# A change to a kernel

A Trainium2 kernel in raw Bass for eight cores. Each change is traced through the code before it is run; then its result is given, and at the end why.

## The inputs

The reference program's inputs, by name, type and shape, before any split over the cores:

~~~text
L0_attn_a_x: float32 [8, 2048, 1024]
L0_attn_a_Wq: float32 [1024, 1024]
L0_attn_a_Wk: float32 [1024, 1024]
L0_attn_a_Wv: float32 [1024, 1024]
L0_attn_b_norm1_w: float32 [1024]
L0_attn_b_Wq: float32 [1024, 1024]
L0_attn_b_Wk: float32 [1024, 1024]
L0_attn_b_Wv: float32 [1024, 1024]
L0_attn_b_beta_w: float32 [1024, 1]
L0_attn_b_beta_b: float32 [1]
L0_attn_b_Wo: float32 [1024, 1024]
L0_attn_b_alpha_logit: float32 [1024]
L0_attn_b_norm2_w: float32 [1024]
L0_attn_b_w_gate: float32 [1024, 2048]
L0_attn_b_w_up: float32 [1024, 2048]
L0_attn_b_w_down: float32 [2048, 1024]
L0_ffn_w_router: float32 [1024]
L0_ffn_W1: float32 [1024, 4096]
L0_ffn_b1: float32 [4096]
L0_ffn_W2: float32 [4096, 1024]
L0_ffn_b2: float32 [1024]
~~~

## The kernel

This version passes the check below. Parts that the changes do not touch are left out, as marked.

~~~python
import numpy as np
import ml_dtypes
from contextlib import ExitStack
import concourse.bass as bass
import concourse.mybir as mybir
from concourse.bass_utils import run_bass_kernel_spmd
F32 = mybir.dt.float32
BF16 = mybir.dt.bfloat16
I32 = mybir.dt.int32
AF = mybir.ActivationFunctionType
ALU = mybir.AluOpType
AX = mybir.AxisListType.X
BF = ml_dtypes.bfloat16
P = 128
B = 8
T = 2048
D = 1024
HID = 2048
FF = 4096
GAMMA = 0.96875
C2 = 256
# ... lines 22 to 28 stand in the diff
NSLOT = 8
NPE = 7
def build_consts():
    c = {}
    c['ident16'] = np.eye(P, dtype=np.float32).astype(BF)
    c['ident32'] = np.eye(P, dtype=np.float32)
    c['ones32'] = np.ones((P, P), dtype=np.float32)
    jj = np.arange(P)[:, None]
    ii = np.arange(P)[None, :]
    c['mask_jle'] = (jj <= ii).astype(np.float32).astype(BF)
    c['mask_gt'] = (jj > ii).astype(np.float32).astype(BF)
# ... lines 40 to 48 stand in the diff
    mean_scale = [-1.0 if bi in DVE_STATS else -32.0 for bi in range(B)]
    c['mean_scale'] = np.tile(np.array(mean_scale, dtype=np.float32), (P, 1))
    return c
SIGNALS = [
# ... lines 53 to 126 left out
    [('v0_score', 1), ('v1_score', 1)],
    [('v0_sdiag', 4), ('v1_sdiag', 4)],
# ... lines 129 to 147 stand in the diff
    [('v0_h1mm', 64), ('v1_h1mm', 64)],
    [('v0_gelu', 64), ('v1_gelu', 64)],
# ... lines 150 to 161 left out
    [('zrow', 16)],
    [('v0_ldw1', 64), ('v1_ldw1', 64)],
# ... lines 164 to 170 stand in the diff
    def __init__(self, nc, es):
        self.nc = nc
        self.es = es
    def sb(self, name, shape, dtype):
        return self.es.enter_context(self.nc.sbuf_tensor(name, list(shape), dtype))
    def ps(self, name, shape, dtype=F32):
        return self.es.enter_context(self.nc.psum_tensor(name, list(shape), dtype))
def build_nc():
    consts = build_consts()
    nc = bass.Bass('TRN2', target_bir_lowering=False)
    x_all = nc.dram_tensor('x_all', [B, T, D], F32, kind='ExternalInput').ap()
    wD = {}
    for nm, shape in [('aWq', [D, D]), ('aWk', [D, D]), ('aWv', [D, D]), ('f_router', [1, D]), ('fW1', [D, FF]), ('fb1', [P, FF // P]), ('fW2', [FF, D]), ('fb2', [1, D]), ('b_n1', [P, D // P]), ('bWq', [D, D]), ('bWk', [D, D]), ('bWv', [D, D]), ('b_betaw', [P, D // P]), ('b_betab', [1, 1]), ('bWo', [D, D]), ('b_alpha', [P, D // P]), ('b_n2', [P, D // P]), ('b_gate', [D, HID]), ('b_up', [D, HID]), ('b_down', [HID, D])]:
        wD[nm] = nc.dram_tensor(nm, shape, F32, kind='ExternalInput').ap()
    cD = {}
    for nm, arr in consts.items():
# ... lines 187 to 193 stand in the diff
    es = ExitStack()
    with es:
        b = Mem(nc, es)
        emit(b, consts, cD, wD, x_all, out, sel_dram, upd_dram, y_dram)
    return nc
def emit(b, consts, cD, wD, x_all, out, sel_dram, upd_dram, y_dram):
# ... lines 200 to 208 left out
    def sem(name):
        return handles[name]
    def at(name, count):
        return bases[name] + count
    def total(name):
        return totals[name]
    bc_reg = nc.gpsimd.alloc_register('bc_reg')
    bc2_reg = nc.gpsimd.alloc_register('bc2_reg')
    bcz_reg = nc.gpsimd.alloc_register('bcz_reg')
    x_tok = b.sb('x_tok', (P, NT * D), F32)
    cS = {}
    for nm, arr in consts.items():
        dt = BF16 if arr.dtype == BF else F32
        cS[nm] = b.sb('cs_' + nm, arr.shape, dt)
    st = {nm: b.sb('st_' + nm, (P, NT), F32) for nm in ['rstd', 'nmr', 'rstd1']}
    ag2 = b.sb('st_ag2', (P, 2 * NT), F32)
# ... lines 225 to 231 stand in the diff
    w_sel = b.sb('w_sel', (P, 8), F32)
    fb1_s = b.sb('fb1_s', (P, FF // P), F32)
# ... lines 234 to 246 left out
    m_rec, m_score, m_dot, m_a1, m_a2, m_red, m_nb, m_cum = (coef[:, k * NT:(k + 1) * NT] for k in range(8))
    arena = (nc.sbuf_base + 31) // 32 * 32
    def at_kib(name, shape, dtype, kib):
        return nc.alloc_sbuf_tensor_at(name, list(shape), dtype, offset=arena + int(kib * 1024))
# ... lines 251 to 257 left out
    dot_scrs = [[dot_scr[:, 0:D], dot_scr[:, D:2 * D]], [m_rot[0][:, :], m_rot[1][:, :]]]
    r_bcs = [at_kib('r_bc', (P, D), F32, 120), at_kib('r_bc1', (P, D), F32, 130.25)]
# ... lines 260 to 269 stand in the diff
        pa = [es_ps.enter_context(nc.psum_tensor(f'{name}_a{i}', [P, 512], F32)) for i in range(6)]
        pr = es_ps.enter_context(nc.psum_tensor(f'{name}_r', [P, 1024], F32))
        es_ps.close()
        return pa, pr
    def center_router(v, r_bc):
        v.tensor_reduce(out=m_red[:, 0:1], in_=r_bc[:, :], axis=AX, op=ALU.add)
        v.drain()
        v.tensor_scalar(out=m_red[:, 0:1], in0=m_red[:, 0:1], scalar1=-1.0 / D, scalar2=None, op0=ALU.mult)
        v.drain()
        v.tensor_scalar(out=r_bc[:, :], in0=r_bc[:, :], scalar1=m_red[:, 0:1], scalar2=None, op0=ALU.add)
        v.drain()
    def router_dot_tile(v, inv, tt, i):
        v.scalar_tensor_tensor(out=dot_scrs[inv][i % 2], in0=x_tok[:, tt * D:(tt + 1) * D], scalar=1.0, in1=r_bcs[inv][:, :],
                               op0=ALU.mult, op1=ALU.mult, accum_out=m_dot[:, tt:tt + 1])
        if i % 2 == 1:
            v.drain()
    def emit_attn_a():
# ... lines 287 to 352 left out
        def attn_a_gpsimd(g):
            g.reg_mov(bc_reg, T // 2 - 1)
            g.reg_mov(bc2_reg, T - 1)
            g.reg_mov(bcz_reg, T // 2)
            for nm in consts:
                g.dma_start(out=cS[nm][:, :], in_=cD[nm]).then_inc(sem('ld_c'), 16)
# ... lines 359 to 361 left out
            for gi in range(NGRP):
                g.wait_ge(sem('a_coef'), at('a_coef', gi + 1))
                for j in range(4):
# ... lines 365 to 369 left out
                    g.tensor_scalar(out=diag_of(n), in0=cS['ident32'][:, :], scalar1=coef[:, n:n + 1], scalar2=1.0,
                                    op0=ALU.mult, op1=ALU.mult).then_inc(sem('a_diag'), 1)
# ... lines 372 to 380 left out
            for i in range(NT - 2):
# ... lines 382 to 386 left out
                g.dma_start(out=x_tok[:, tt * D:(tt + 1) * D], in_=x_all[0, tt * P:(tt + 1) * P, :],
                            accum_op=ALU.add).then_inc(sem(f'a_xadd{i % 4}'), 16)
            g.wait_ge(sem('a_xsum'), at('a_xsum', 2))
            g.dma_start(out=mod_buf[0]['w1'][:, :].rearrange('p (k n) -> p k n', k=ND),
                        in_=wD['fW1'].rearrange('(k p) n -> p k n', p=P)[:, :, 0:D]).then_inc(sem('v0_ldw1'), 16)
            g.dma_start(out=mod_buf[0]['w2'][:, :].rearrange('p (k n) -> p k n', k=ND),
# ... lines 393 to 468 left out
        def attn_a_tensor(t):
            t.wait_ge(sem('ld_c'), at('ld_c', total('ld_c')))
            t.wait_ge(sem('a_wvdiag'), at('a_wvdiag', 1))
            for dt in range(ND):
                ii = t.matmul(qps[:, dt * P:(dt + 1) * P], lhsT=cS['ones32'][:, :], rhs=wvd[:, dt * P:(dt + 1) * P],
# ... lines 474 to 489 left out
            def own_transpose(tt):
# ... lines 491 to 493 left out
                for dt in range(ND):
                    ii = t.transpose(out=trq[:, dt * P:(dt + 1) * P], in_=ownln[:, dt * P:(dt + 1) * P],
                                     identity=cS['ident16'][:, :])
# ... lines 497 to 510 left out
            def y_transpose(tt):
# ... lines 512 to 514 left out
                for dt in range(ND):
                    ii = t.transpose(out=try_[:, dt * P:(dt + 1) * P], in_=y16[:, dt * P:(dt + 1) * P],
                                     identity=cS['ident16'][:, :])
# ... lines 518 to 547 left out
        def attn_a_vector(v):
            for dt in (0, 1, 4, 5):
                if dt % 2 == 0:
                    v.wait_ge(sem(f'a_wv{dt // 2}'), at(f'a_wv{dt // 2}', 16))
                ii = v.tensor_reduce(out=wvs_col[:, dt:dt + 1], in_=wv32[:, dt * D:(dt + 1) * D], axis=AX, op=ALU.add)
            ii.then_inc(sem('a_wvsum_v'), 1)
            def tiles(gi):
                for j in range(4):
# ... lines 556 to 561 left out
                    v.scalar_tensor_tensor(out=scr_v[:, j % 2 * D:(j % 2 + 1) * D], in0=x_tile(n), scalar=1.0, in1=wvs_bc[:, :],
                                           op0=ALU.mult, op1=ALU.mult, accum_out=dotw[:, n:n + 1])
# ... lines 564 to 570 left out
            def coefs(gi):
                c0 = 4 * gi
                v.wait_ge(sem('a_stat'), at('a_stat', gi + 1))
                v.tensor_scalar(out=inv4[:, 0:4], in0=mv[:, 2 * c0 + 1:2 * c0 + 8:2], scalar1=1e-05, scalar2=None, op0=ALU.add)
                if gi % 2 == 0:
                    tt = gi // 2
                    v.tensor_scalar(out=nmean[:, tt:tt + 1], in0=mv[:, 2 * c0:2 * c0 + 1], scalar1=-1.0, scalar2=None, op0=ALU.mult)
# ... lines 578 to 580 left out
                v.tensor_tensor(out=coef[:, c0:c0 + 4], in0=dotw[:, c0:c0 + 4], in1=inv8[:, c0:c0 + 4],
                                op=ALU.mult).then_inc(sem('a_coef'), 1)
                v.drain()
            def mean_term(tt):
                c0 = B * tt
                v.tensor_tensor(out=aw8[:, 0:B], in0=coef[:, c0:c0 + B], in1=cS['mean_scale'][:, :], op=ALU.mult)
                v.drain()
                v.scalar_tensor_tensor(out=aw8[:, B:2 * B], in0=mv[:, 2 * c0:2 * c0 + 16:2], scalar=1.0, in1=aw8[:, 0:B],
                                       op0=ALU.mult, op1=ALU.mult, accum_out=nbias[:, tt:tt + 1])
# ... lines 590 to 594 left out
            def y_finish(tt):
# ... lines 596 to 600 left out
                for h in range(2):
                    ii = v.scalar_tensor_tensor(out=y16[:, h * 512:(h + 1) * 512], in0=yps[tt % 2][:, h * 512:(h + 1) * 512],
                                                scalar=nbias[:, tt:tt + 1], in1=z_of(tt)[:, h * 512:(h + 1) * 512], op0=ALU.add, op1=ALU.add)
# ... lines 604 to 609 left out
            v.wait_ge(sem('ld_c'), at('ld_c', total('ld_c')))
            v.drain()
            for dt in range(ND):
                ii = v.tensor_scalar(out=wvd[:, dt * P:(dt + 1) * P], in0=cS['ident32'][:, :], scalar1=wvs_col[:, dt:dt + 1],
                                     scalar2=None, op0=ALU.mult)
            ii.then_inc(sem('a_wvdiag'), 1)
            v.wait_ge(sem('a_wvmm'), at('a_wvmm', 1))
            v.tensor_reduce(out=wvs_mean, in_=qps[:, :], axis=AX, op=ALU.add)
            v.drain()
            v.tensor_scalar(out=wvs_mean, in0=wvs_mean, scalar1=-1.0 / D, scalar2=None, op0=ALU.mult)
            v.drain()
            v.tensor_scalar(out=wvs_bc[:, :], in0=qps[:, :], scalar1=wvs_mean, scalar2=None, op0=ALU.add)
# ... lines 622 to 643 left out
            for c in range(ND):
                sc = s_fm[:, (c % 2) * T:(c % 2 + 1) * T]
                v.wait_ge(sem('a_mmm'), at('a_mmm', c + 1))
                v.tensor_tensor_scan(out=sc[:, 1:T], data0=decay[:, 1:T], data1=mps[c % 2][:, 1:T], initial=0.0,
                                     op0=ALU.mult, op1=ALU.add).then_inc(sem('a_scan'), 1)
# ... lines 649 to 651 left out
                for side in range(2):
                    tt = c + side * (NT // 2)
                    v.tensor_tensor(out=x_tok[:, tt * D:(tt + 1) * D], in0=x_tok[:, tt * D:(tt + 1) * D],
                                    in1=sc[:, side::2], op=ALU.mult).then_inc(sem('a_prod'), 1)
# ... lines 656 to 660 left out
            for side in range(2):
                tt = ND - 1 + side * (NT // 2)
                v.tensor_tensor(out=x_tok[:, tt * D:(tt + 1) * D], in0=x_tok[:, tt * D:(tt + 1) * D],
                                in1=x_last[:, side * D:(side + 1) * D], op=ALU.add).then_inc(sem('a_xsum'), 1)
# ... lines 665 to 672 left out
            v.tensor_scalar(out=ag2[:, 2 * NT - 2:2 * NT - 1], in0=ag2[:, 2 * NT - 2:2 * NT - 1], scalar1=1.0 / 32.0, scalar2=None, op0=ALU.mult)
# ... lines 674 to 700 left out
        for tt in (2 * j, 2 * j + 1):
            v.bn_stats(bn12[:, 12 * tt:12 * tt + 6], x_tok[:, tt * D:tt * D + 512])
            v.bn_stats(bn12[:, 12 * tt + 6:12 * tt + 12], x_tok[:, tt * D + 512:(tt + 1) * D])
    def norm_group_roots(v, g):
        v.drain()
        for tt in range(4 * g, 4 * g + 4):
# ... lines 707 to 709 left out
        v.tensor_scalar(out=ab_v8[:, 8 * g:8 * g + 4], in0=var4, scalar1=1e-05, scalar2=None, op0=ALU.add)
        v.tensor_scalar(out=ab_v8[:, 8 * g + 4:8 * g + 8], in0=var4, scalar1=1.0 + 1e-06, scalar2=1e-11, op0=ALU.mult, op1=ALU.add)
# ... lines 712 to 716 left out
    def norm_scales(v, g):
# ... lines 718 to 720 left out
        v.scalar_tensor_tensor(out=ab_nb[:, 4 * g:4 * g + 4], in0=mean4, scalar=-1.0, in1=ab_sq8[:, 8 * g:8 * g + 4],
                               op0=ALU.mult, op1=ALU.mult)
        v.tensor_copy(asc[:, 4 * g:4 * g + 4], ab_sq8[:, 8 * g + 4:8 * g + 8])
        v.scalar_tensor_tensor(out=bsc[:, 4 * g:4 * g + 4], in0=mean4, scalar=-1.0, in1=ab_sq8[:, 8 * g + 4:8 * g + 8],
                               op0=ALU.mult, op1=ALU.mult).then_inc(sem('ab_asc'), 1)
    def emit_mod(inv):
        V = f'v{inv}_'
        NQ4 = FF // D
        L = mod_buf[inv]
        xn, acc, sel_fm, sel_tok, h1q, w1, w2 = (L[k] for k in ('xn', 'acc', 'sel_fm', 'sel_tok', 'h1q', 'w1', 'w2'))
        sdg, cmp_ = L['sdg'], L['cmp']
        b2_bc = b2_bcs[inv]
# ... lines 733 to 743 stand in the diff
        selps = [es_ps.enter_context(nc.psum_tensor(V + f'selps{i}', [P, D], BF16)) for i in range(2)]
        pos = es_ps.enter_context(nc.psum_tensor(V + 'pos', [P, 512], F32))
        es_ps.close()
        es_ps = ExitStack()
        h1ps = [es_ps.enter_context(nc.psum_tensor(V + f'h1ps{i}', [P, 512], F32)) for i in range(4)]
        h2ps = [es_ps.enter_context(nc.psum_tensor(V + f'h2ps{i}', [P, 512], F32)) for i in range(4)]
# ... lines 750 to 761 stand in the diff
                            in_=wD['fW1'].rearrange('(k p) n -> p k n', p=P)[:, :, q * D:(q + 1) * D]).then_inc(sem(V + 'ldw1'), 16)
                g.wait_ge(sem(V + 'h2mm'), at(V + 'h2mm', 16 * q))
                g.dma_start(out=w2[:, :].rearrange('p (k n) -> p k n', k=ND),
# ... lines 765 to 772 left out
                if inv == 0 and q == 2:
                    g.wait_ge(sem(V + 'h2ev'), at(V + 'h2ev', 16))
# ... lines 775 to 781 stand in the diff
                        g.wait_ge(sem(V + 'xln'), at(V + 'xln', tt + 1))
                    if tt == 8:
                        g.wait_ge(sem(V + 'xln'), at(V + 'xln', NT))
                    g.indirect_dma_start(out=x_tok[:, tt * D:(tt + 1) * D], out_offset=None, in_=upd_dram.ap()[0:1 + P * min(tt + 1, 8), :],
                                         in_offset=bass.IndirectOffsetOnAxis(idx_add[:, tt:tt + 1], axis=0), bounds_check=bcz_reg,
                                         oob_is_err=True, compute_op=ALU.add).then_inc(sem(f'ab_xin{tt // 2}'), 16)
            else:
                g.wait_ge(sem(V + 'xst'), at(V + 'xst', 64))
                for rt in range(8):
                    g.wait_ge(sem(V + 'h2ev'), at(V + 'h2ev', 48 + 2 * rt + 2))
                    g.indirect_dma_start(out=out, out_offset=bass.IndirectOffsetOnAxis(idx_sel[:, rt:rt + 1], axis=0),
                                         in_=acc[:, rt * D:(rt + 1) * D], in_offset=None, bounds_check=bc2_reg, oob_is_err=True,
                                         compute_op=ALU.add).then_inc(sem(V + 'sadd'), 16)
# ... lines 795 to 805 stand in the diff
                    if rt >= 2:
                        s.wait_ge(sem(V + f'upd{rt % 2}'), at(V + f'upd{rt % 2}', 16 * (rt // 2)))
                    s.dma_start(out=upd_dram.ap()[1 + rt * P:1 + (rt + 1) * P, :], in_=acc[:, rt * D:(rt + 1) * D]).then_inc(sem(V + f'upd{rt % 2}'), 16)
# ... lines 809 to 814 stand in the diff
        @blk.vector
        def mod_vector(v):
# ... lines 817 to 819 left out
            v.tensor_scalar(out=m_rec[:, :], in0=ag2[:, 1::2], scalar1=1e-05, scalar2=None, op0=ALU.add)
# ... lines 821 to 824 left out
            v.tensor_tensor(out=m_score[:, :], in0=m_dot[:, :], in1=st['rstd'][:, :], op=ALU.mult).then_inc(sem(V + 'score'), 1)
            v.scalar_tensor_tensor(out=st['nmr'][:, :], in0=ag2[:, 0::2], scalar=mean_f, in1=st['rstd'][:, :], op0=ALU.mult, op1=ALU.mult)
            v.tensor_scalar(out=st['rstd1'][:, :], in0=st['rstd'][:, :], scalar1=1.0, scalar2=None, op0=ALU.add).then_inc(sem(V + 'nmr'), 1)
            v.drain()
            for g in range(4):
# ... lines 830 to 836 stand in the diff
                    v.wait_ge(sem(V + 'rks'), at(V + 'rks', J - 1))
                c0 = J % 2 * T
                n = T - (J + 1) * P
                ii = v.scalar_tensor_tensor(out=cmp_[:, c0:c0 + P], in0=bc[:, J * P:(J + 1) * P], scalar=m_score[:, J:J + 1],
                                            in1=cS['mask_jlt'][:, :], op0=ALU.is_le, op1=ALU.mult, accum_out=m_a2[:, J:J + 1])
                if n > 0:
                    ii = v.tensor_scalar(out=cmp_[:, c0 + P:c0 + P + n], in0=bc[:, (J + 1) * P:T], scalar1=m_score[:, J:J + 1],
                                         scalar2=None, op0=ALU.is_le, op1=ALU.add, accum_out=m_a1[:, J:J + 1])
                ii.then_inc(sem(V + 'cmp'), 1)
            def rank_finish(g):
                v.wait_ge(sem(V + 'rks'), at(V + 'rks', 4 * g + 4))
                lo, hi = 4 * g, 4 * g + 4
                cols = slice(lo, hi)
                v.tensor_tensor(out=m_nb[:, cols], in0=m_a1[:, cols], in1=m_a2[:, cols], op=ALU.add)
                for J in range(lo, hi):
                    v.tensor_reduce(out=m_red[:, J:J + 1], in_=rk[:, J:J + 16 * J + 1:16], axis=AX, op=ALU.add)
                v.drain()
                v.tensor_tensor(out=m_nb[:, cols], in0=m_nb[:, cols], in1=cS['nlater'][:, cols], op=ALU.subtract)
                v.drain()
                v.scalar_tensor_tensor(out=m_flag[:, cols], in0=m_red[:, cols], scalar=-(T // 2), in1=m_nb[:, cols], op0=ALU.add, op1=ALU.is_lt)
                v.drain()
                n = min(hi + 1, NT) - lo - 1
# ... lines 859 to 871 stand in the diff
            for J in range(NT):
# ... lines 873 to 889 stand in the diff
                q, u = divmod(m, 16)
                rt, h = divmod(u, 2)
                v.wait_ge(sem(V + 'h2mm'), at(V + 'h2mm', m + 1))
                a_ = acc[:, rt * D + h * 512:rt * D + (h + 1) * 512]
                if u == 0:
                    v.drain()
                if q == 0:
                    v.tensor_tensor(out=a_, in0=h2ps[m % 4][:, :], in1=b2_bc[:, h * 512:(h + 1) * 512],
                                    op=ALU.add).then_inc(sem(V + 'h2ev'), 1)
                else:
                    if q == 1 and h == 0:
                        v.wait_ge(sem(V + 'scl'), at(V + 'scl', rt + 1))
                    v.scalar_tensor_tensor(out=a_, in0=h2ps[m % 4][:, :], scalar=w_sel[:, rt:rt + 1], in1=a_,
                                           op0=ALU.mult, op1=ALU.add).then_inc(sem(V + 'h2ev'), 1)
# ... lines 904 to 906 left out
        def mod_scalar(s):
# ... lines 908 to 910 left out
            s.activation(out=meta_w, in_=m_score[:, :], func=AF.Sigmoid)
            s.wait_ge(sem(V + 'nmr'), at(V + 'nmr', 1))
            for tt in range(NT):
                s.activation(out=xn[:, tt * SELW:tt * SELW + D], in_=x_tok[:, tt * D:(tt + 1) * D], func=AF.Identity,
                             scale=st['rstd'][:, tt:tt + 1], bias=st['nmr'][:, tt:tt + 1]).then_inc(sem(V + 'xn'), 1)
            for tt in range(NT):
# ... lines 917 to 925 stand in the diff
                             bias=fb1_s[:, q * 8 + ft:q * 8 + ft + 1]).then_inc(sem(V + 'gelu'), 1)
                if q == 1 and u >= 8:
                    rt = u - 8
                    s.wait_ge(sem(V + 'h2ev'), at(V + 'h2ev', 2 * rt + 2))
                    s.activation(out=acc[:, rt * D:(rt + 1) * D], in_=acc[:, rt * D:(rt + 1) * D], func=AF.Identity,
                                 scale=w_sel[:, rt:rt + 1]).then_inc(sem(V + 'scl'), 1)
        @blk.tensor
        def mod_tensor(t):
# ... lines 934 to 937 left out
            for g in range(4):
                t.wait_ge(sem(V + 'sdiag'), at(V + 'sdiag', g + 1))
                t.matmul(bc[:, g * 512:(g + 1) * 512], lhsT=cS['ones32'][:, :], rhs=sdg[:, g * 512:(g + 1) * 512],
                         start=True, stop=True).then_inc(sem(V + 'bc'), 1)
            def positions(g):
                t.wait_ge(sem(V + 'flag'), at(V + 'flag', g + 1))
                t.matmul(pos[:, 4 * g:4 * g + 4], lhsT=cS['mask_jlt'][:, :], rhs=m_flag[:, 4 * g:4 * g + 4], start=True, stop=False)
                t.matmul(pos[:, 4 * g:4 * g + 4], lhsT=cS['ones32'][:, :], rhs=m_cum[:, 4 * g:4 * g + 4],
                         start=False, stop=True).then_inc(sem(V + 'pos'), 1)
            for J in range(NT):
                c0 = J % 2 * T
                t.wait_ge(sem(V + 'cmp'), at(V + 'cmp', J + 1))
                if J >= 4 and J % 4 == 0:
                    positions(J // 4 - 1)
                for I in range(J, NT):
                    ii = t.matmul(rk[:, J * 16 + I:J * 16 + I + 1], lhsT=cmp_[:, c0 + (I - J) * P:c0 + (I - J + 1) * P],
# ... lines 954 to 967 stand in the diff
                    n = 16 * q + u
                    h, ft = divmod(u, 8)
# ... lines 970 to 972 left out
                        t.wait_ge(sem(V + 'gelu'), at(V + 'gelu', n - 3))
                    for dt in range(ND):
# ... lines 975 to 980 stand in the diff
                    rt, h = divmod(u, 2)
                    if u % 8 == 0:
# ... lines 983 to 985 left out
                    for ff in range(8):
                        ii = t.matmul(h2ps[m % 4][:, :], lhsT=h1q[:, ff * D + rt * P:ff * D + (rt + 1) * P],
                                      rhs=w2[:, ff * D + h * 512:ff * D + (h + 1) * 512], start=ff == 0, stop=ff == 7)
# ... lines 989 to 992 left out
    es_mtr.enter_context(nc.psum_tensor('ab_mpad', [P, T], F32))
    mtr = [es_mtr.enter_context(nc.psum_tensor(f'ab_mtr{i}', [P, D], BF16)) for i in range(2)]
    es_mtr.close()
    def m_group_sums(v, lo, hi):
        v.drain()
        for tt in range(lo, hi):
            v.bn_aggr(ag2[:, 2 * tt:2 * tt + 2], bn12[:, 12 * tt:12 * tt + 12])
        v.drain()
        v.tensor_tensor(out=ab_ms[:, lo:hi], in0=ag2[:, 2 * lo:2 * hi:2], in1=ag2[:, 2 * lo:2 * hi:2], op=ALU.mult)
        v.drain()
        v.scalar_tensor_tensor(out=ab_ms[:, lo:hi], in0=ag2[:, 2 * lo + 1:2 * hi:2], scalar=1e-06, in1=ab_ms[:, lo:hi],
                               op0=ALU.add, op1=ALU.add)
# ... lines 1005 to 1015 left out
    def m_transpose(t, tt):
# ... lines 1017 to 1019 left out
        for dt in range(ND):
            ii = t.transpose(out=mtr[tt % 2][:, dt * P:(dt + 1) * P], in_=m_rot[tt % 2][:, dt * P:(dt + 1) * P],
                             identity=cS['ident16'][:, :])
        ii.then_inc(sem('ab_m_htr'), 1)
    def m_evict(v, tt):
        v.wait_ge(sem('ab_m_htr'), at('ab_m_htr', tt + 1))
        v.tensor_tensor(out=xfm16[:, :].rearrange('p (dt t) -> p dt t', dt=ND)[:, :, tt * P:(tt + 1) * P],
                        in0=mtr[tt % 2][:, :].rearrange('p (dt t) -> p dt t', dt=ND),
                        in1=n2w.unsqueeze(2).to_broadcast([P, ND, P]), op=ALU.mult).then_inc(sem('ab_m_hev'), 1)
    def emit_attnb():
        V = 'ab_'
# ... lines 1031 to 1063 left out
        def fm_sb(buf, sb, dt, lo=0, hi=512):
# ... lines 1065 to 1128 left out
        def attn_b_vector(v):
            def h_evict(tt):
                v.wait_ge(sem(V + 'htr'), at(V + 'htr', tt + 1))
                sb, tl = divmod(tt, 4)
                v.tensor_tensor(out=h_fm[:, sb * 4096:(sb + 1) * 4096].rearrange('p (dt t) -> p dt t', dt=ND)[:, :, tl * P:(tl + 1) * P],
                                in0=htr[tt % 2][:, :].rearrange('p (dt t) -> p dt t', dt=ND),
                                in1=n1w.unsqueeze(2).to_broadcast([P, ND, P]), op=ALU.mult).then_inc(sem(V + 'hev'), 1)
# ... lines 1136 to 1157 left out
            v.tensor_scalar(out=ab_eb[:, :], in0=ab_asig[:, :], scalar1=-1.0, scalar2=1.0, op0=ALU.mult, op1=ALU.add)
# ... lines 1159 to 1161 left out
            for c in range(ND):
                v.wait_ge(sem(V + 'vmm'), at(V + 'vmm', c + 1))
                v.tensor_tensor_scan(out=v_fm[:, c * T:(c + 1) * T], data0=ab_eb[:, c:c + 1].to_broadcast([P, T]), data1=big[c % 2][:, :],
                                     initial=0.0, op0=ALU.mult, op1=ALU.add).then_inc(sem(V + 'vscan'), 1)
            v.wait_ge(sem(V + 'wo_ld'), at(V + 'wo_ld', 16))
            for dt in range(ND):
                ii = v.tensor_scalar(out=bwo[:, dt * D:(dt + 1) * D], in0=bwo[:, dt * D:(dt + 1) * D], scalar1=ab_asig[:, dt:dt + 1],
                                     scalar2=None, op0=ALU.mult)
# ... lines 1170 to 1172 left out
            for g in range(4):
                v.wait_ge(sem(V + 'dgmm'), at(V + 'dgmm', g + 1))
                for q in range(4):
                    k = 4 * g + q
                    v.scalar_tensor_tensor(out=inv_p[:, k * P:(k + 1) * P], in0=dgram[g][:, q * P:(q + 1) * P], scalar=1.0,
                                           in1=cS['ident32'][:, :], op0=ALU.mult, op1=ALU.mult, accum_out=ab_ss[:, k:k + 1])
# ... lines 1179 to 1184 left out
            v.scalar_tensor_tensor(out=ab_negc, in0=ab_q2[:, :], scalar=-1.0, in1=ab_beta[:, :], op0=ALU.mult, op1=ALU.mult)
            v.drain()
            for k in range(NT):
                ii = v.scalar_tensor_tensor(out=inv_p[:, k * P:(k + 1) * P], in0=dgram[k // 4][:, k % 4 * P:(k % 4 + 1) * P],
                                            scalar=ab_negc[:, k:k + 1], in1=cS['mask_gt'][:, :], op0=ALU.mult, op1=ALU.mult)
            ii.then_inc(sem(V + 'P0'), 1)
            v.drain()
            for g, kind, lev in INV:
                cols = slice(g * 512, (g + 1) * 512)
                k = 6 * g + lev
                if kind == 'T':
                    v.wait_ge(sem(V + 'invT'), at(V + 'invT', g + 1))
                    v.tensor_copy(inv_pt, bank0h[:, :])
                    v.tensor_tensor(out=inv_mt[:, cols].rearrange('p (q t) -> p q t', q=4), in0=bank0h[:, :].rearrange('p (q t) -> p q t', q=4),
                                    in1=cS['ident16'][:, :].unsqueeze(1).to_broadcast([P, 4, P]), op=ALU.add).then_inc(sem(V + 'invTe'), 1)
                elif kind == 'A':
                    v.wait_ge(sem(V + 'invA'), at(V + 'invA', k))
                    ii = v.tensor_copy(inv_p[:, cols], bankA[:, :])
# ... lines 1203 to 1205 left out
                else:
                    v.wait_ge(sem(V + 'invC'), at(V + 'invC', k))
                    v.drain()
                    v.tensor_tensor(out=inv_mt[:, cols], in0=bankC[:, :], in1=inv_mt[:, cols], op=ALU.add).then_inc(sem(V + 'invCe'), 1)
# ... lines 1210 to 1527 left out
    def emit_mlp():
        V = 'ab_'
        NTB = NT // 4
        psA, psR = stage_psum('mlp')
        @blk.vector
        def mlp_vector(v):
# ... lines 1534 to 1546 left out
            for fh in range(2):
                for tb in range(NTB):
                    gidx = fh * NTB + tb
# ... lines 1550 to 1556 left out
                    for ttl in range(4):
                        v.wait_ge(sem(V + 'm_dmm'), at(V + 'm_dmm', 4 * gidx + ttl + 1))
# ... lines 1559 to 1562 left out
                        for nh in range(2):
                            src = psA[4 + ttl % 2][:, 0:512] if nh == 0 else psR[:, ttl % 2 * 512:ttl % 2 * 512 + 512]
                            v.tensor_tensor(out=x_tok[:, tt * D + nh * 512:tt * D + (nh + 1) * 512], in0=src, in1=x_tok[:, tt * D + nh * 512:tt * D + (nh + 1) * 512], op=ALU.add).then_inc(sem(V + 'm_xadd'), 1)
# ... lines 1566 to 1570 left out
        def mlp_scalar(s):
            m_group_root(s, 14, 15)
            m_normalize(s, 14)
            for fh in range(2):
                for tb in range(NTB):
                    gidx = fh * NTB + tb
# ... lines 1577 to 1586 left out
        def mlp_tensor(t):
            for fh in range(2):
                t.wait_ge(sem(V + f'wg{fh}'), at(V + f'wg{fh}', 16))
                for tb in range(NTB):
                    gidx = fh * NTB + tb
# ... lines 1592 to 1616 left out
                    for ttl in range(4):
# ... lines 1618 to 1620 left out
                        for nh in range(2):
                            dst = psA[4 + ttl % 2][:, 0:512] if nh == 0 else psR[:, ttl % 2 * 512:ttl % 2 * 512 + 512]
                            for ff in range(ND):
                                if ttl == 0 and nh == 0:
                                    t.wait_ge(sem(V + 'm_pev'), at(V + 'm_pev', gidx * ND + ff + 1))
# ... lines 1626 to 1628 left out
        def mlp_gpsimd(g):
# ... lines 1630 to 1649 left out
            for tt in range(NT):
# ... lines 1651 to 1661 left out
                g.dma_start(out=x_tok[:, tt * D:(tt + 1) * D], in_=y_dram[tt * P:(tt + 1) * P, :],
                            accum_op=ALU.add).then_inc(sem(V + f'pk{tt % 4}'), 16)
# ... lines 1664 to 1686 left out
~~~

## The check

Each version is built for the chip and then run in the instruction-level simulator with its race detector on. The run must end, and the outputs must be finite and agree with the reference within bounds. A version can fail by a data race, a semaphore race, a deadlock, NaN or inf, wrong values, a read of memory that it has not written, or a refusal by the build. The simulator fills memory that was never written with NaN and refuses most reads of bytes that still belong to an earlier tile.

## Change 1, to the kernel above

~~~diff
--- before.py
+++ after.py
@@ -22,7 +22,7 @@
 NT = T // P
 ND = D // P
 NDC = T // C2
-SELW = D + 4
+SELW = D + 2
 DVE_STATS = (0, 4)
 NGRP = 2 * NT
 NUNIT = 4 * NT
@@ -40,9 +40,15 @@
     c['mask_jlt'] = (jj < ii).astype(np.float32).astype(BF)
     c['ones16'] = np.ones((P, 1), dtype=np.float32).astype(BF)
     tok = np.arange(P)[:, None] + P * np.arange(NT)[None, :]
-    c['tokid'] = tok.astype(np.float32)
     c['nlater'] = (T - 1 - tok).astype(np.float32)
     c['tokbig'] = (2 * T + tok).astype(np.float32)
+    c['lane16'] = np.tile(np.arange(P, dtype=np.float32), (P, 1)).astype(BF)
+    perm = np.zeros((P, 32), dtype=np.float32)
+    perm[:, 0:8] = np.arange(8)
+    perm[:, 8:15] = P * np.arange(1, 8)
+    perm[:, 15:31] = P * np.arange(NT)
+    perm[:, 31] = np.arange(P)
+    c['perm'] = perm
     c['nident16'] = (-np.eye(P, dtype=np.float32)).astype(BF)
     c['eps_ln'] = np.full((P, 1), 1e-05, dtype=np.float32)
     c['eps_rms'] = np.full((P, 1), 1e-06, dtype=np.float32)
@@ -129,19 +135,25 @@
     [('v0_bc', 4), ('v1_bc', 4)],
     [('v0_cmp', 16), ('v1_cmp', 16)],
     [('v0_rks', 16), ('v1_rks', 16)],
-    [('v0_idx', 4), ('v1_idx', 4)],
+    [('v0_oneh', 16), ('v1_oneh', 16)],
+    [('v0_rowmm', 1), ('v1_rowmm', 1)],
+    [('v0_rows', 1), ('v1_rows', 1)],
     [('v0_flag', 4), ('v1_flag', 4)],
     [('v0_pos', 4), ('v1_pos', 4)],
-    [('v0_gidx', 4)],
+    [('v0_gidx', 1)],
     [('v0_xn', 16), ('v1_xn', 16)],
-    [('v0_scat0', 64), ('v1_scat0', 64)],
-    [('v0_scat1', 64), ('v1_scat1', 64)],
-    [('v0_scat2', 64), ('v1_scat2', 64)],
-    [('v0_scat3', 64), ('v1_scat3', 64)],
-    [('v0_selld0', 16), ('v1_selld0', 16)],
-    [('v0_selld1', 16), ('v1_selld1', 16)],
-    [('v0_selld2', 16), ('v1_selld2', 16)],
-    [('v0_selld3', 16), ('v1_selld3', 16)],
+    [('v0_xnst0', 64), ('v1_xnst0', 64)],
+    [('v0_xnst1', 64), ('v1_xnst1', 64)],
+    [('v0_xnst2', 64), ('v1_xnst2', 64)],
+    [('v0_xnst3', 64), ('v1_xnst3', 64)],
+    [('v0_gat0', 16), ('v1_gat0', 16)],
+    [('v0_gat1', 16), ('v1_gat1', 16)],
+    [('v0_gat2', 16), ('v1_gat2', 16)],
+    [('v0_gat3', 16), ('v1_gat3', 16)],
+    [('v0_gat4', 16), ('v1_gat4', 16)],
+    [('v0_gat5', 16), ('v1_gat5', 16)],
+    [('v0_gat6', 16), ('v1_gat6', 16)],
+    [('v0_gat7', 16), ('v1_gat7', 16)],
     [('v0_selt', 8), ('v1_selt', 8)],
     [('v0_selev', 8), ('v1_selev', 8)],
     [('v0_meta', 1), ('v1_meta', 1)],
@@ -164,7 +176,7 @@
     [('v0_ldw2', 64), ('v1_ldw2', 64)],
     [('v0_ldr', 16), ('v1_ldr', 16)],
     [('v0_ldb2', 16), ('v1_ldb2', 16)],
-    [('ld_c', 224)],
+    [('ld_c', 240)],
     [('ld_fb1', 16)],
 ]
 class Mem:
@@ -187,7 +199,7 @@
         dt = BF16 if arr.dtype == BF else F32
         cD[nm] = nc.dram_tensor('c_' + nm, list(arr.shape), dt, kind='ExternalInput').ap()
     out = nc.dram_tensor('out', [T, D], F32, kind='ExternalOutput').ap()
-    sel_dram = nc.dram_tensor('sel_dram', [T // 2, SELW // 2], F32)
+    sel_dram = nc.dram_tensor('sel_dram', [T, SELW // 2], F32)
     y_dram = nc.dram_tensor('y_dram', [T, D], F32)
     upd_dram = nc.dram_tensor('upd_dram', [T // 2 + 1, D], F32)
     cD['zrow'] = nc.dram_tensor('c_zrow', [1, D], F32, kind='ExternalInput').ap()
@@ -225,7 +237,6 @@
     yag = b.sb('yst_ag', (P, 256), F32)
     swv_tmp = b.sb('swv_tmp', (1, 1), F32)
     bt16 = b.sb('ab_bt16', (P, ND), BF16)
-    idx_tok = b.sb('idx_tok', (P, NT), I32)
     idx_add = b.sb('idx_add', (P, NT), I32)
     m_flag = b.sb('m_flag', (P, NT), BF16)
     idx_sel = b.sb('idx_sel', (P, 8), I32)
@@ -260,10 +271,13 @@
     b2_bcs = [at_kib('b2_bc', (P, D), F32, 124), at_kib('b2_bc1', (P, D), F32, 84)]
     bwk = at_kib('bwk', (P, ND * D), BF16, 100)
     bwv = at_kib('bwv', (P, ND * D), BF16, 116)
-    MOD_AT = [dict(xn=0, acc=0, sel_fm=34, w1=50, sel_tok=66, h1q=66, w2=84, sdg=100, cmp=108),
-              dict(xn=34, acc=34, sel_fm=0, w1=98, sel_tok=66.25, h1q=66.25, w2=114, sdg=16, cmp=24)]
+    MOD_AT = [dict(xn=0, acc=0, sel_fm=34, w1=50, sel_tok=100, h1q=66, w2=84, sdg=100, cmp=108),
+              dict(xn=34, acc=34, sel_fm=0, w1=98, sel_tok=16, h1q=66.25, w2=114, sdg=16, cmp=24)]
     MOD_SHAPE = dict(xn=((P, NT * SELW), BF16), acc=((P, 8 * D), F32), sel_fm=((P, ND * D), BF16), w1=((P, ND * D), BF16),
                      sel_tok=((P, 8 * SELW), BF16), h1q=((P, 8 * D), BF16), w2=((P, ND * D), BF16), sdg=((P, T), F32), cmp=((P, 2 * T), BF16))
+    for at_ in MOD_AT:
+        at_.update(onehot=at_['sdg'], rowv=at_['sdg'] + 4, prm=at_['sdg'] + 5)
+    MOD_SHAPE.update(onehot=((P, NT * P), BF16), rowv=((P, 16 * NT), BF16), prm=((P, 18 * NT), F32))
     mod_buf = [{nm: at_kib(f'm{inv}_{nm}', MOD_SHAPE[nm][0], MOD_SHAPE[nm][1], kib) for nm, kib in MOD_AT[inv].items()} for inv in range(2)]
     def stage_psum(name):
         es_ps = ExitStack()
@@ -733,11 +747,13 @@
         mean_f = -32.0 if inv == 0 else -1.0
         selv = sel_dram.ap()
         xn32 = xn.bitcast(F32)
-        xni = xn.bitcast(I32)
-        meta_w = xn32[:, :].rearrange('p (tt e) -> p tt e', tt=NT)[:, :, 513]
-        meta_i = xni[:, :].rearrange('p (tt e) -> p tt e', tt=NT)[:, :, 512]
-        sel_i = sel_tok.bitcast(I32)[:, :].rearrange('p (c e) -> p c e', c=8)[:, :, 512]
-        sel_w = sel_tok.bitcast(F32)[:, :].rearrange('p (c e) -> p c e', c=8)[:, :, 513]
+        meta_w = xn32[:, :].rearrange('p (tt e) -> p tt e', tt=NT)[:, :, 512]
+        sel32 = sel_tok.bitcast(F32)
+        sel_w = sel32[:, :].rearrange('p (c e) -> p c e', c=8)[:, :, 512]
+        onehot, rowv, prm = L['onehot'], L['rowv'], L['prm']
+        val_p, val_t = rowv[:, 0:8 * NT], rowv[:, 8 * NT:16 * NT]
+        prm_oh, prm_ge = prm[:, 0:8 * NT], prm[:, 8 * NT:15 * NT]
+        prm_pos, prm_col, prm_lane = (prm[:, (15 + k) * NT:(16 + k) * NT] for k in range(3))
         es_ps = ExitStack()
         bc = es_ps.enter_context(nc.psum_tensor(V + 'bc', [P, T], F32))
         rk = es_ps.enter_context(nc.psum_tensor(V + 'rk', [P, 512], F32))
@@ -750,12 +766,13 @@
         es_ps.close()
         @blk.gpsimd
         def mod_gpsimd(g):
-            for tt in range(NT):
-                g.wait_ge(sem(V + 'idx'), at(V + 'idx', tt // 4 + 1))
-                g.wait_ge(sem(V + 'xn'), at(V + 'xn', tt + 1))
-                g.indirect_dma_start(out=selv, out_offset=bass.IndirectOffsetOnAxis(idx_tok[:, tt:tt + 1], axis=0),
-                                     in_=xn32[:, tt * SELW // 2:(tt + 1) * SELW // 2], in_offset=None, bounds_check=bc_reg,
-                                     oob_is_err=False).then_inc(sem(V + f'scat{tt // 4}'), 16)
+            for j in range(4):
+                g.wait_ge(sem(V + f'xnst{j}'), at(V + f'xnst{j}', 64))
+            g.wait_ge(sem(V + 'rows'), at(V + 'rows', 1))
+            for c in range(8):
+                g.indirect_dma_start(out=sel32[:, c * SELW // 2:(c + 1) * SELW // 2], out_offset=None, in_=selv,
+                                     in_offset=bass.IndirectOffsetOnAxis(idx_sel[:, c:c + 1], axis=0), bounds_check=bc2_reg,
+                                     oob_is_err=True).then_inc(sem(V + f'gat{c}'), 16)
             for q in range(1, NQ4):
                 g.wait_ge(sem(V + 'h1mm'), at(V + 'h1mm', 16 * q))
                 g.dma_start(out=w1[:, :].rearrange('p (k n) -> p k n', k=ND),
@@ -775,7 +792,7 @@
                     g.dma_start(out=bwv[:, :].rearrange('p (k n) -> p k n', k=ND), in_=wD['bWv'].rearrange('(k p) n -> p k n', p=P)).then_inc(sem('ab_wv_ld'), 16)
             if inv == 0:
                 g.wait_ge(sem('zrow'), at('zrow', 16))
-                g.wait_ge(sem(V + 'gidx'), at(V + 'gidx', 4))
+                g.wait_ge(sem(V + 'gidx'), at(V + 'gidx', 1))
                 for tt in range(NT):
                     if tt < 8:
                         g.wait_ge(sem(V + f'upd{tt % 2}'), at(V + f'upd{tt % 2}', 16 * (tt // 2 + 1)))
@@ -795,11 +812,10 @@
                 g.wait_ge(sem(V + 'sadd'), at(V + 'sadd', 128))
         @blk.sync
         def mod_sync(s):
-            for j in range(4):
-                s.wait_ge(sem(V + f'scat{j}'), at(V + f'scat{j}', 64))
-            for j in range(4):
-                s.dma_start(out=sel_tok.bitcast(F32)[:, j * SELW:(j + 1) * SELW].rearrange('p (c e) -> p c e', c=2),
-                            in_=selv[2 * j * P:2 * (j + 1) * P, :].rearrange('(c p) e -> p c e', p=P)).then_inc(sem(V + f'selld{j}'), 16)
+            for tt in range(NT):
+                s.wait_ge(sem(V + 'xn'), at(V + 'xn', tt + 1))
+                s.dma_start(out=selv[tt * P:(tt + 1) * P, :],
+                            in_=xn32[:, tt * SELW // 2:(tt + 1) * SELW // 2]).then_inc(sem(V + f'xnst{tt // 4}'), 16)
             if inv == 0:
                 for rt in range(8):
                     s.wait_ge(sem(V + 'h2ev'), at(V + 'h2ev', 48 + 2 * rt + 2))
@@ -809,6 +825,8 @@
             else:
                 dv = out.rearrange('(tt p) d -> p tt d', p=P)
                 xv = x_tok[:, :].rearrange('p (tt d) -> p tt d', tt=NT)
+                for c in range(8):
+                    s.wait_ge(sem(V + f'gat{c}'), at(V + f'gat{c}', 16))
                 for j in range(4):
                     s.wait_ge(sem(V + 'xln'), at(V + 'xln', 4 * (j + 1)))
                     s.dma_start(out=dv[:, 4 * j:4 * j + 4, :], in_=xv[:, 4 * j:4 * j + 4, :]).then_inc(sem(V + 'xst'), 16)
@@ -830,7 +848,6 @@
                 v.tensor_tensor(out=sdg[:, g * 512:(g + 1) * 512].rearrange('p (q t) -> p q t', q=4),
                                 in0=cS['ident32'][:, :].unsqueeze(1).to_broadcast([P, 4, P]),
                                 in1=m_score[:, 4 * g:4 * g + 4].unsqueeze(2).to_broadcast([P, 4, P]), op=ALU.mult).then_inc(sem(V + 'sdiag'), 1)
-            v.tensor_copy(meta_i, cS['tokid'][:, :])
             def rank_step(J):
                 v.wait_ge(sem(V + 'bc'), at(V + 'bc', 4))
                 if J >= 2:
@@ -859,13 +876,31 @@
                 v.tensor_tensor_scan(out=m_cum[:, lo + 1:lo + 1 + n], data0=cS['ones32'][:, 0:n], data1=m_flag[:, lo:lo + n],
                                      initial=m_cum[:, lo:lo + 1], op0=ALU.mult, op1=ALU.add).then_inc(sem(V + 'flag'), 1)
                 v.scalar_tensor_tensor(out=m_nb[:, cols], in0=m_flag[:, cols], scalar=0.0, in1=cS['tokbig'][:, cols], op0=ALU.is_equal, op1=ALU.mult)
-            def place(g):
-                cols = slice(4 * g, 4 * g + 4)
-                v.wait_ge(sem(V + 'pos'), at(V + 'pos', g + 1))
+            def token_rows():
+                perm = cS['perm']
+                v.wait_ge(sem(V + 'pos'), at(V + 'pos', 4))
                 v.drain()
-                v.tensor_tensor(out=idx_tok[:, cols], in0=pos[:, cols], in1=m_nb[:, cols], op=ALU.add).then_inc(sem(V + 'idx'), 1)
+                v.tensor_tensor(out=prm_pos, in0=pos[:, 0:NT], in1=m_nb[:, :], op=ALU.add)
+                v.drain()
+                v.tensor_tensor(out=prm_ge.rearrange('p (t k) -> p t k', t=NT), in0=prm_pos.unsqueeze(2).to_broadcast([P, NT, 7]),
+                                in1=perm[:, 8:15].unsqueeze(1).to_broadcast([P, NT, 7]), op=ALU.is_ge)
+                v.drain()
+                v.tensor_reduce(out=prm_col, in_=prm_ge.rearrange('p (t k) -> p t k', t=NT), axis=AX, op=ALU.add)
+                v.drain()
+                v.scalar_tensor_tensor(out=prm_lane, in0=prm_col, scalar=-float(P), in1=prm_pos, op0=ALU.mult, op1=ALU.add)
+                v.tensor_tensor(out=prm_oh.rearrange('p (t k) -> p t k', t=NT), in0=prm_col.unsqueeze(2).to_broadcast([P, NT, 8]),
+                                in1=perm[:, 0:8].unsqueeze(1).to_broadcast([P, NT, 8]), op=ALU.is_equal)
+                v.drain()
+                v.tensor_scalar(out=val_p, in0=prm_oh, scalar1=perm[:, 31:32], scalar2=None, op0=ALU.mult)
+                v.tensor_tensor(out=val_t.rearrange('p (t k) -> p t k', t=NT), in0=prm_oh.rearrange('p (t k) -> p t k', t=NT),
+                                in1=perm[:, 15:31].unsqueeze(2).to_broadcast([P, NT, 8]), op=ALU.mult)
+                for tt in range(NT):
+                    v.tensor_scalar(out=onehot[:, tt * P:(tt + 1) * P], in0=cS['lane16'][:, :], scalar1=prm_lane[:, tt:tt + 1],
+                                    scalar2=None, op0=ALU.is_equal).then_inc(sem(V + 'oneh'), 1)
+                v.wait_ge(sem(V + 'rowmm'), at(V + 'rowmm', 1))
+                v.tensor_copy(idx_sel[:, :], rk[:, 256:264]).then_inc(sem(V + 'rows'), 1)
                 if inv == 0:
-                    v.scalar_tensor_tensor(out=idx_add[:, cols], in0=pos[:, cols], scalar=1.0, in1=m_flag[:, cols],
+                    v.scalar_tensor_tensor(out=idx_add[:, :], in0=pos[:, 0:NT], scalar=1.0, in1=m_flag[:, :],
                                            op0=ALU.add, op1=ALU.mult).then_inc(sem(V + 'gidx'), 1)
             v.memset(m_a1[:, NT - 1:NT], 0.0)
             v.memset(m_cum[:, 0:1], 0.0)
@@ -873,17 +908,14 @@
                 rank_step(J)
                 if J >= 4 and J % 4 == 0:
                     rank_finish(J // 4 - 1)
-                if J >= 4 and J % 4 == 1:
-                    place(J // 4 - 1)
             rank_finish(3)
-            place(3)
+            token_rows()
             sfm = sel_fm[:, :].rearrange('p (dt r) -> p dt r', dt=ND)
             for c in range(8):
                 v.wait_ge(sem(V + 'selt'), at(V + 'selt', c + 1))
                 v.tensor_copy(sfm[:, :, c * P:(c + 1) * P], selps[c % 2][:, :].rearrange('p (dt r) -> p dt r', dt=ND)).then_inc(sem(V + 'selev'), 1)
-            for j in range(4):
-                v.wait_ge(sem(V + f'selld{j}'), at(V + f'selld{j}', 16))
-            v.tensor_copy(idx_sel[:, :], sel_i)
+            for c in range(8):
+                v.wait_ge(sem(V + f'gat{c}'), at(V + f'gat{c}', 16))
             v.tensor_copy(w_sel[:, :], sel_w).then_inc(sem(V + 'meta'), 1)
             v.wait_ge(sem(V + 'ldb2'), at(V + 'ldb2', 16))
             for m in range(64):
@@ -917,9 +949,10 @@
                 s.activation(out=x_tok[:, tt * D:(tt + 1) * D], in_=x_tok[:, tt * D:(tt + 1) * D], func=AF.Identity,
                              scale=st['rstd1'][:, tt:tt + 1], bias=st['nmr'][:, tt:tt + 1]).then_inc(sem(V + 'xln'), 1)
             s.wait_ge(sem('ld_fb1'), at('ld_fb1', 16))
-            s.wait_ge(sem(V + 'meta'), at(V + 'meta', 1))
             for n in range(64):
                 q, u = divmod(n, 16)
+                if n == 24:
+                    s.wait_ge(sem(V + 'meta'), at(V + 'meta', 1))
                 h, ft = divmod(u, 8)
                 s.wait_ge(sem(V + 'h1mm'), at(V + 'h1mm', n + 1))
                 s.activation(out=h1q[:, ft * D + h * 512:ft * D + (h + 1) * 512], in_=h1ps[n % 4][:, :], func=AF.Gelu_apprx_tanh,
@@ -954,14 +987,22 @@
                                   rhs=cS['ones16'][:, :], start=True, stop=True)
                 ii.then_inc(sem(V + 'rks'), 1)
             positions(3)
-            for c in range(8):
-                t.wait_ge(sem(V + f'selld{c // 2}'), at(V + f'selld{c // 2}', 16))
+            for tt in range(NT):
+                t.wait_ge(sem(V + 'oneh'), at(V + 'oneh', tt + 1))
+                t.matmul(rk[:, 256:264], lhsT=onehot[:, tt * P:(tt + 1) * P], rhs=val_p[:, 8 * tt:8 * (tt + 1)], start=tt == 0, stop=False)
+                ii = t.matmul(rk[:, 256:264], lhsT=onehot[:, tt * P:(tt + 1) * P], rhs=val_t[:, 8 * tt:8 * (tt + 1)],
+                              start=False, stop=tt == NT - 1)
+            ii.then_inc(sem(V + 'rowmm'), 1)
+            def sel_transpose(c):
+                t.wait_ge(sem(V + f'gat{c}'), at(V + f'gat{c}', 16))
                 if c >= 2:
                     t.wait_ge(sem(V + 'selev'), at(V + 'selev', c - 1))
                 for dt in range(ND):
                     ii = t.transpose(out=selps[c % 2][:, dt * P:(dt + 1) * P], in_=sel_tok[:, c * SELW + dt * P:c * SELW + (dt + 1) * P],
                                      identity=cS['ident16'][:, :])
                 ii.then_inc(sem(V + 'selt'), 1)
+            for c in range(4):
+                sel_transpose(c)
             for q in range(NQ4):
                 t.wait_ge(sem(V + 'ldw1'), at(V + 'ldw1', 16 * (q + 1)))
                 for u in range(16):
@@ -975,6 +1016,8 @@
                         ii = t.matmul(h1ps[n % 4][:, :], lhsT=w1[:, dt * D + ft * P:dt * D + (ft + 1) * P],
                                       rhs=sel_fm[:, dt * D + h * 512:dt * D + (h + 1) * 512], start=dt == 0, stop=dt == ND - 1)
                     ii.then_inc(sem(V + 'h1mm'), 1)
+                    if q == 0 and 1 <= u <= 4:
+                        sel_transpose(u + 3)
                 t.wait_ge(sem(V + 'ldw2'), at(V + 'ldw2', 16 * (q + 1)))
                 for u in range(16):
                     m = 16 * q + u
~~~

### Trace

1. Hunks in order.
 - `SELW` goes from D+4 to D+2.
 - Constants: `tokid` out, `lane16` and `perm` in.
 - Signals: `idx`, `scat*`, `selld*` out; `oneh`, `rowmm`, `rows`, `xnst0..3`, `gat0..7` in; `v0_gidx` 4 to 1; `ld_c` 224 to 240.
 - `sel_dram` grows to T rows; `idx_tok` goes.
 - Arena: `sel_tok` moves to 100 (inv 0) and 16 (inv 1); `onehot`, `rowv`, `prm` lie on `sdg`.
 - Views: `meta_w`, `sel_w` at word 512; `prm_*`, `val_*`.
 - gpsimd: eight gathers replace sixteen scatters. sync: sixteen stores, plus `gat` waits for inv 1.
 - vector: `token_rows` replaces `place`; `gat` waits precede `w_sel`.
 - scalar: `meta` wait moves to n=24.
 - tensor: 32 small matmuls into `rk[:, 256:264]`; transposes 4..7 move among the h1 matmuls.

2. Row layout. SELW is 1026 bf16, or 513 fp32 words. A row has 512 words of data and word 512 for the weight. `tt * SELW // 2` gives 0, 513, 4104 (tt=8), 7695 (tt=15), all exact. `meta_w` reads word 512 of every row, and `sel_w` the same. `sel_dram` is [2048, 513], so shapes match. Scalar writes `meta_w` before the activations that raise `xn`, so each store's wait on `xn` tt+1 covers both parts of its row.

3. Constants. The passing 224 is 14 consts: ident16, ident32, ones32, three masks, ones16, tokid, nlater, tokbig, nident16, eps_ln, eps_rms, mean_scale. Minus one plus two is 15, times 16 is 240. `perm` slices have widths 8, 7, 16 and 1, total 32. Fixed SBUF grows by 256+128-64-64 = 256 bytes; the total cannot be formed from the printed lines.

4. Arena, inv 0. `sel_tok` is 8\*1026\*2 = 16416 bytes, 100 to 116.03 KiB. It lies over `sdg` (100..108), over part of `cmp` (108..124), and over `onehot` 100..104, `rowv` 104..104.5, `prm` 105..106.13. Can a gather land before these are read? The gather waits for `rows`, raised by the `idx_sel` copy after `v.wait_ge(sem(V + 'rowmm')...)`. `rowmm` sits on the last PE matmul, and matmuls complete in order by the Trainium skill (TensorE). All `onehot`, `rowv` and `cmp` reads are over. Vector's `prm` reads precede the last `oneh`. Closed by `rowmm`. The later `idx_add` reads only `pos` and `m_flag`.

5. Does `bwk` (100..116) or `bwv` (116..132) overwrite `sel_tok` too early? `bwv` stands after `h2ev` 16. The exact place of the `bwk` load is left out, but any load after the q=1 wait `h2mm` 16 is behind twelve or so evictions, hence behind the `w_sel` copy, provided the four `h2ps` buffers are guarded; that guard is in left-out lines.

6. Arena, inv 1. `sel_tok` 16..32.03, `xn` 34..66.06, `sel_fm` 0..16, `h1q` from 66.25. Among the `MOD_AT` buffers there is no new overlap except with `sdg`/`cmp`, closed as in step 4. `acc` lies on `xn`: vector waits for all eight `gat`, each gather is behind all `xnst` at 64, so the stores have read `xn` before the first `acc` write.

7. Overlays before `token_rows`. `prm` overwrites `sdg` read by the `bc` matmuls. Vector waits for `pos` 4, which PE raises long after them. Closed.

8. Arithmetic. Selected tokens have pos 0..1023 and `m_nb` 0; the others have at least 4096. Pos 0: ge count 0, lane 0. Pos 500: thresholds 128, 256, 384 met, col 3, lane 116. Pos 1023: col 7, lane 127. Unselected: col 7, lane at least 4096-896 = 3200, so its one-hot is all zero. `val_p` is p (at most 127), `val_t` is 128\*tt (at most 1920 = 15\*128); both are exact in bf16. The product `onehot.T @ val` gives out[lane, col] = p + 128\*tt. That is the token whose row the stores put at `selv[tt * P + p]`. The cast to I32 is exact.

9. Vector hazards. `prm_pos`, `prm_ge`, `prm_col` and the `prm_lane`/`prm_oh` pair are each followed by a drain before use. The last `m_nb` write is followed by the first drain of `token_rows`. `val_p`, `val_t` and `onehot` are read only by PE after `oneh`; VectorE is a strict FIFO by the Trainium skill (PSUM), so the increment on a later op covers both `val` writes, as `wvd`'s loop also relies on. `onehot[tt]` uses `prm_lane` after the drain.

10. PSUM. `bc` takes 4 banks, `rk` 1, `selps` 2, `pos` 1: eight. Rank columns reach 16\*15+15 = 255, so 256..263 are free. Could `start` at tt=0 harm the rank sums? It clears bits only, and those sums were read by `rank_finish(3)` before `oneh`. The flags are start once, then 31 accumulations, no other group in the bank. No concurrent engine is in it: the copy waits for `rowmm`. `idx_add` reads the `pos` bank while PE only writes `selps`.

11. Indirect operands. `idx_sel[:, c:c+1]` is int32, `bc2_reg` is T-1, and indices are at most 2047. Eight gathers write all 8\*513 words, so no unwritten byte is read. Each has its own semaphore. Four stores share each `xnst`, but the wait is for the full 64, which the DMA page of the Trainium skill requires.

12. Interleaved transposes. c=0..3 run first, then h1 u=0, u=1 then c=4, up to u=4 then c=7. c=4 waits for `selev` 3, met after c=2 is copied; c=7 waits for `selev` 6. The h=0 matmuls read `sel_fm` columns 0..511, filled by c=0..3; writes for c=4 start at column 512 of each block. Could the unseen wait before the matmul demand `selev` 8 at n=0? Then PE would stop before c=4. The three lines there are left out; nothing printed shows it, and a per-half wait also fits. This stays an open point.

13. Banks after reallocation. `h1ps` aliases `bc` (banks 0..3), disjoint from `selps` in 5 and 6. `h2ps` aliases 4..7 and starts after all sixteen h1 matmuls of q=0. Its use of 5 and 6 needs `selev` 8, which the h=1 data needs as well; the `idx_add` read of bank 7 precedes every `selev`.

14. Scalar. Was the early `meta` wait protecting `h1q`? It used to, since `sel_tok` shared 66 KiB; now it does not. `w_sel` is first used at q=1, u=8, n=24, exactly at the new wait. Vector reaches `meta` after `selev` 8, which PE gives during q=0; with n below 24 unblocked, gelu feeds `h1ps` reuse. No cycle.

15. Sync, inv 1: the `gat` waits precede `xst`; gpsimd issues gathers before it waits for `xst`. No cycle. For inv 0, one `gidx` increment meets one wait.

16. Weighing. No printed line gives a fault. The riskiest access is the gather into `sel_tok` over `onehot`, `rowv` and `cmp`, closed by `rowmm` then `rows`. What remains are the unseen place of the `bwk` load, the unseen `h2ps` guard, the unseen `selev` wait and the space total. The forecast is that the version passes.

Verdict before the run: it passes the check (chance of passing: 83 in 100).

### Result

The version passed the check. It also gave the right result on a Trainium2 chip.

## Why change 1 passed

A near version read memory that it had not written, or went out of bounds:

~~~text
RuntimeError: Attempt to read data for sbuf tensor m0_sel_tok_62 (id: 63) accessed memory that's potentially conflicting with
  - m0_h1q_63 (line 261, 
~~~

From that version to this one:

~~~diff
--- before.py
+++ after.py
@@ -272,6 +272,6 @@
     bwk = at_kib('bwk', (P, ND * D), BF16, 100)
     bwv = at_kib('bwv', (P, ND * D), BF16, 116)
-    MOD_AT = [dict(xn=0, acc=0, sel_fm=34, w1=50, sel_tok=66, h1q=66, w2=84, sdg=100, cmp=108),
-              dict(xn=34, acc=34, sel_fm=0, w1=98, sel_tok=66.25, h1q=66.25, w2=114, sdg=16, cmp=24)]
+    MOD_AT = [dict(xn=0, acc=0, sel_fm=34, w1=50, sel_tok=100, h1q=66, w2=84, sdg=100, cmp=108),
+              dict(xn=34, acc=34, sel_fm=0, w1=98, sel_tok=16, h1q=66.25, w2=114, sdg=16, cmp=24)]
     MOD_SHAPE = dict(xn=((P, NT * SELW), BF16), acc=((P, 8 * D), F32), sel_fm=((P, ND * D), BF16), w1=((P, ND * D), BF16),
                      sel_tok=((P, 8 * SELW), BF16), h1q=((P, 8 * D), BF16), w2=((P, ND * D), BF16), sdg=((P, T), F32), cmp=((P, 2 * T), BF16))
~~~

The risk is the lifetime of `sel_tok`. Scalar's `meta` wait now stands at `if n == 24:`, so the gelu writes to `h1q` start before vector runs `v.tensor_copy(w_sel[:, :], sel_w)`. The old wait before the loop kept `h1q` off `sel_tok` at 66 KiB.

Placement now protects the bytes. Inv 0 has `sel_tok=100, h1q=66`: `sel_tok` takes 16416 bytes from 100 KiB and `h1q` ends at 82. Inv 1 has `sel_tok=16, h1q=66.25`. The new location reuses `onehot`, `rowv`, `prm` and `cmp` space, which is dead once `rowmm` leads to `rows`, for which the gathers wait.

The near version kept `sel_tok` and `h1q` together, at 66 KiB in inv 0 and at 66.25 KiB in inv 1. The message names a read of `m0_sel_tok` against `m0_h1q`. The likely reader is `sel_w`: row 0's weight is at bytes 2048 to 2051, and gelu n=1 writes bytes 2048 to 3071. Vector copies `sel_w` after `selev` 8, while the c=7 transpose follows the h1 matmuls of u=4, so gelu n=1 may already have run. By offsets the c=4..7 transposes miss the earlier gelu writes. The rule, from the task's statement of the simulator and the message, is that most reads of bytes which belong to another tensor are refused.

The trace in hindsight. The forecast was right. Step 14 decided it: it saw that the `meta` wait had guarded the shared 66 KiB and that the move removes the need. Step 16 ranked the gather over `onehot` as riskiest, while the near run failed on `h1q`.

Step 4, "`cmp` (108..124)": `cmp` is 2\*2048\*2 = 8192 bytes, so 108..116. Step 14, "`selev` 8, which PE gives": vector's copy raises `selev`; PE raises `selt`.

Steps 5, 12 and 13 rested on left-out waits (the `bwk` load, the `h2ps` guard, the `selev` wait before the h1 matmuls), and step 3 left the space total open. The pass settles these for the simulator and build, and the chip run gave the right result.

To carry over. When a wait is moved later in a kernel with hand-placed SBUF buffers, list every buffer whose reuse that wait guarded, small strided metadata reads included, and check byte ranges for overlap with the writes it now lets through.
